# A change to a kernel

A Trainium2 kernel in raw Bass. Each change is traced through the code before it is run; then its result is given, and at the end why.

## The inputs

From the reference program:

~~~python
kernel_name = 'mk_adaln_ffn_d1_seqx_r4_5d9366'
~~~

The reference program's inputs, by name, type and shape:

~~~text
x: float32 [8, 256, 256]
cond_256: float32 [8, 64]
L0_cond_q_right: float32 [4, 64]
L0_cond_spectral_gate: float32 [1, 1, 1, 64]
L0_ffn_router_w: float32 [256, 8]
L0_ffn_router_b: float32 [8]
L0_ffn_w1: float32 [8, 256, 2048]
L0_ffn_b1: float32 [8, 2048]
L0_ffn_w2: float32 [8, 1024, 256]
L0_ffn_b2: float32 [8, 256]
~~~

## The kernel

This version passes the check below. Parts that the changes do not touch are left out, as marked.

~~~python
import concourse.bass as bass
from concourse import mybir
from contextlib import ExitStack
def adaln_moe_ffn_kernel(nc, x, cond, q_right, gate, router_w, router_b, w1, b1, w2, b2, out):
    F32 = mybir.dt.float32
    F32R = mybir.dt.float32r
    BF16 = mybir.dt.bfloat16
    F16 = mybir.dt.float16
    I32 = mybir.dt.int32
    ALU = mybir.AluOpType
    ACT = mybir.ActivationFunctionType
    AX = mybir.AxisListType
    P = 128
    BATCH, SEQ, DIM = x.shape
    TOK = BATCH * SEQ
    NB = TOK // P
    NE = router_w.shape[1]
    HID = w2.shape[1]
    QC = 4
    COLS = 32
    GROUPS = P // COLS
    QD = DIM // QC
    KH = DIM // P
    JH = QD // KH
    NC = HID // P
    ITEM = 512
    NSUB = ITEM // P
    SIZES = (224, 272, 336, 512)
    BLOCKS = [(size + P - 1) // P for size in SIZES]
    WIDTH = {blocks: max(size for size, b in zip(SIZES, BLOCKS) if b == blocks) for blocks in BLOCKS}
    TURNED = 3
    SPARE = TOK // ITEM - 1
    TAB = NE + SPARE
    UNIT = 1024
    W1U = KH * 2 * HID // UNIT
    W2U = HID // P * DIM // UNIT
    CPU1 = NC // W1U
    RING = 3
    CARRIED = NC + 1 - RING
    YB = 3
    CONSTS = 9
    SIG_RING = 4
    BIG = 4096
    EPS = 1e-8
    x_flat = x.rearrange("b s d -> (b s) d")
    out_flat = out.rearrange("b s d -> (b s) d")
    x_rows = nc.dram_tensor("x_rows", (TOK, 2 * DIM), F32, kind="Internal").ap()
    ctx = ExitStack()
    with ctx:
        def sb(name, cols, dt=F32, rows=P):
            return ctx.enter_context(nc.sbuf_tensor(name, [rows, cols], dt))
        def ps(name, cols=512):
            return ctx.enter_context(nc.psum_tensor(name, [P, cols], F32))
        def sem(name):
            return ctx.enter_context(nc.semaphore(name))
        w1_raw = sb("w1_raw", W1U * UNIT)
        w2_raw = sb("w2_raw", W2U * UNIT)
        w1_hi = sb("w1_hi", W1U * UNIT, F32R)
        w1_lo = sb("w1_lo", W1U * UNIT, F32R)
# ... lines 60 to 64 left out
        x_tok = x_own[:, :].rearrange("p (n d) -> p n d", n=NB)
        sig = arena[:, 0:SIG_RING * ITEM].rearrange("p (c t) -> p c t", c=SIG_RING)
        u32 = arena[:, SIG_RING * ITEM:8 * ITEM].rearrange("p (c t) -> p c t", c=8 - SIG_RING)
        x_turn = sb("x_turn", NB * DIM)
        x_t = x_turn[:, :].rearrange("p (k t) -> p k t", k=KH)
        u_hi = sb("u_hi", NC * ITEM, F32R)
        u_lo = sb("u_lo", NC * ITEM, F32R)
        xr_hi = sb("xr_hi", KH * ITEM, F32R)
        xr_lo = sb("xr_lo", KH * ITEM, F32R)
        work = sb("work", NB * P)
        logits_t = sb("logits_t", ITEM)
        ROW = 2 * DIM
        pairs = [x_turn[:, 0:NSUB * ROW], x_turn[:, NSUB * ROW:2 * NSUB * ROW], x_own[:, 0:NSUB * ROW]]
        b_t = sb("b_t", P + KH * NE)
        b1_t = b_t[:, 0:P]
        b2_t = b_t[:, P:P + KH * NE]
        yt = sb("yt", KH * ITEM)
        scratch = sb("scratch", 1280)
        g_idx = sb("g_idx", TAB * NSUB, I32)
        s_idx = sb("s_idx", TAB * NSUB, I32)
        ctrl = sb("ctrl", 2 + TAB, I32)
        ident = sb("ident", P)
        iota = sb("iota", P)
        lower = sb("lower", P, BF16)
        ones16 = sb("ones16", P, BF16)
        ones = sb("ones", P)
        tok_1 = sb("tok_1", NB)
        sizes = sb("sizes", len(SIZES) - 1)
        table_warm = sb("table_warm", 1)
        rev = sb("rev", NE)
        spare_at = sb("spare_at", NE)
        mask_j = sb("mask_j", JH)
        mask_c = sb("mask_c", QC)
        taken = [0]
        def early(rows, cols):
            taken[0] += cols
            return scratch[0:rows, taken[0] - cols:taken[0]]
        q_rows = sb("q_rows", QD, rows=13)
        b1_rows = early(P, P)
        b2_rows = early(KH * NE, P)
        sgn_l = early(P, 64)
        sgn_r = early(P, 64)
        q_rep = early(13, KH * P)
        qv = sb("qv", KH * 16)
# ... lines 109 to 120 left out
        rb_rows = sb("rb_rows", 1)
        still = sb("still", ITEM, BF16)
        still32 = sb("still32", ITEM)
        mx = sb("mx", NB)
        rank = sb("rank", NB, I32)
        in_row = sb("in_row", NE, BF16)
        e_from = sb("e_from", NB)
        oh = sb("oh", NB * NE, BF16)
        sm = sb("sm", 8 * NE)
# ... lines 130 to 144 left out
        def part(a, at, cols):
            return a[:, at:at + cols]
        TS = TAB * NSUB
        eq, cum, pos = (part(work, a * NB * NE, NB * NE) for a in range(3))
        slot_oh = part(work, 4 * NB * NE, NB * P // 2).bitcast(F16).rearrange("p (n r) -> p n r", n=NB)
        FX = NE * NSUB
# ... lines 151 to 156 left out
        xk_ps = pair[RING - 1]
        turn_ps = pair[0] + pair[1]
        early_ps, late_ps = y_half
# ... lines 160 to 197 left out
        idx_spare_summed = sem("idx_spare_summed")
        moved_ready = sem("moved_ready")
        s_idx_ready = sem("s_idx_ready")
        ctrl_ready = sem("ctrl_ready")
        rot_x_ready = sem("rot_x_ready")
        x_rot_done = sem("x_rot_done")
        x_rows_written = sem("x_rows_written")
        w1_hi_done = [sem(f"w1_hi_done{u}") for u in range(W1U)]
        w1_split = [sem(f"w1_split{u}") for u in range(W1U)]
        w2_hi_done = sem("w2_hi_done")
        w2_split = sem("w2_split")
        gathered = [sem(f"gathered{s}") for s in range(NSUB)]
        x_part_written = sem("x_part_written")
        xg_turned = sem("xg_turned")
        x_rest_turned = sem("x_rest_turned")
        xr_hi_done = [sem(f"xr_hi_done{k}") for k in range(KH)]
        xr_lo_done = [sem(f"xr_lo_done{k}") for k in range(KH)]
        g_done = sem("g_done")
        a_done = sem("a_done")
        sig_done = [sem(f"sig_done{c}") for c in range(NC)]
        pair_free = [sem(f"pair_free{c}") for c in range(NC)]
        u_hi_done = sem("u_hi_done")
        u_lo_done = [sem(f"u_lo_done{c}") for c in range(NC)]
        half_done = [sem(f"half_done{h}") for h in range(KH)]
        yt_set = sem("yt_set")
        yt_done = [sem(f"yt_done{h}") for h in range(KH)]
        y_turned = sem("y_turned")
        last_added = sem("last_added")
        y_done = sem("y_done")
        scattered = [sem(f"scattered{b}") for b in range(YB)]
        block = ctx.enter_context(nc.Block(no_gpsimd_drain=True))
        w1_v = w1.rearrange("e (m k) f -> e k m f", k=KH)
        w2_v = w2.rearrange("e (h c p) d -> e h p c d", h=W2U, p=P)
        def f_size(w):
            return w & 7
        def f_expert(w):
            return (w >> 4) & (NE - 1)
        def raw_unit(u):
            return w1_raw[:, :].rearrange("p (b u f) -> p u b f", b=2 * KH, u=W1U)[:, u]
        def unit_of(w, u):
            return w[:, u * UNIT:(u + 1) * UNIT].rearrange("p (b f) -> p b f", b=2 * KH)
        def load_last(eng):
            return eng.value_load(ctrl[0:1, 0:1], min_val=NE - 1, max_val=TAB - 1)
        def if_blocks(eng, word, body):
            with eng.If(f_size(word) < BLOCKS.index(3)):
                body(2)
            with eng.Else():
                with eng.If(f_size(word) < BLOCKS.index(4)):
                    body(3)
                with eng.Else():
                    body(4)
        def word_register(eng, name):
            return eng.alloc_register(name)
        def load_word(eng, register, i):
            eng.reg_load(register, ctrl[0:1, 1 + i:2 + i])
        def this_word(eng, register):
            return eng.snap(register, min_val=0, max_val=127)
        def spare_expert(eng, i):
            return f_expert(eng.value_load(ctrl[0:1, 1 + i:2 + i], min_val=0, max_val=127))
        def buffer_of(i):
            return i % YB if i < NE else 0
        def wrapped(c, i):
            return i + (2 if c >= CARRIED else 1)
        @block.sync
        def _(sp):
# ... lines 263 to 268 left out
            def load_w1(e, k):
                sp.dma_start(w1_raw[:, k * 2 * HID:(k + 1) * 2 * HID], w1_v[e, k]).then_inc(w1_loaded[k], 16)
            def load_w2(e, h):
                dst = w2_raw[:, h * UNIT:(h + 1) * UNIT].rearrange("p (c d) -> p c d", d=DIM)
                sp.dma_start(dst, w2_v[e, h]).then_inc(w2_loaded[h], 16)
            def load_tile(i, e):
                for u in range(W1U):
                    sp.wait_ge(w1_split[u], i)
                for k in range(KH):
                    load_w1(e, k)
                for h in range(W2U):
                    sp.wait_ge(w2_split, i)
                    load_w2(e, h)
# ... lines 282 to 292 left out
            for e in range(1, NE):
                load_tile(e, e)
            sp.wait_ge(ctrl_ready, 1)
            last_tile = load_last(sp)
            for i in range(NE, TAB):
                with sp.If(last_tile >= i):
                    load_tile(i, spare_expert(sp, i))
        @block.gpsimd
        def _(pool):
            nc.gpsimd.memset(rb_rows[:, :], 0.0).then_inc(pool_chain, 1)
            nc.gpsimd.memset(ones[:, :], 1.0).then_inc(pool_chain, 1)
            nc.gpsimd.memset(ones16[:, :], 1.0).then_inc(pool_chain, 1)
            nc.gpsimd.memset(sgn_l[:, :], 0.0).then_inc(pool_chain, 1)
            nc.gpsimd.memset(sgn_r[:, :], 0.0).then_inc(pool_chain, 1)
            pool.wait_ge(pool_chain, 5)
            nc.gpsimd.affine_select(out=ident[:, :], in_=ones[:, :], compare_op=ALU.is_equal, fill=0.0,
                                    base=0, pattern=[[-1, P]], channel_multiplier=1).then_inc(consts_ready, 1)
            left = ((1, -1, -1, -1), (1, 1, -1, 1), (1, 1, 1, -1), (1, -1, 1, 1))
            right = ((1, -1, -1, -1), (1, 1, 1, -1), (1, -1, 1, 1), (1, 1, -1, 1))
            for a in range(QC):
                for b in range(QC):
                    m = a ^ b
                    conj = 1 if m == 0 else -1
                    nc.gpsimd.memset(sgn_l[:, a * 16 + b * 4 + m:a * 16 + b * 4 + m + 1], float(left[a][b]))
                    last = nc.gpsimd.memset(sgn_r[:, a * 16 + b * 4 + m:a * 16 + b * 4 + m + 1],
                                            float(right[a][b] * conj))
            last.then_inc(consts_ready, 1)
            nc.gpsimd.iota(iota[:, :], pattern=[[1, P]], base=0, channel_multiplier=0,
                           allow_small_or_imprecise_dtypes=True).then_inc(consts_ready, 1)
            nc.gpsimd.iota(iota16[:, :], pattern=[[1, P]], base=0, channel_multiplier=0,
                           allow_small_or_imprecise_dtypes=True).then_inc(consts_ready, 1)
            nc.gpsimd.iota(tok_1[:, :], pattern=[[1, NB]], base=1, channel_multiplier=NB,
                           allow_small_or_imprecise_dtypes=True).then_inc(consts_ready, 1)
            nc.gpsimd.affine_select(out=lower[:, :], in_=ones16[:, :], compare_op=ALU.is_ge, fill=0.0,
                                    base=-1, pattern=[[1, P]], channel_multiplier=-1).then_inc(consts_ready, 1)
            nc.gpsimd.iota(spare_at[:, :], pattern=[[-1, NE]], base=NE - 1, channel_multiplier=0,
                           allow_small_or_imprecise_dtypes=True).then_inc(consts_ready, 1)
            for a in range(3):
                last = nc.gpsimd.memset(sums[a][:, :], 0.0)
            last.then_inc(consts_ready, 1)
            for m, size in enumerate(SIZES[:-1]):
                last = nc.gpsimd.memset(sizes[:, m:m + 1], float(size))
            last.then_inc(consts_ready, 1)
            nc.gpsimd.memset(yt[:, :], 0.0).then_inc(yt_set, 1)
            row_bound = pool.to_reg(TOK - 1)
            links = [5]
            def link(ins):
                links[0] += 1
                ins.then_inc(pool_chain, 1)
                pool.wait_ge(pool_chain, links[0])
            G = nc.gpsimd
            of_token_en = of_token[:, :].rearrange("p (e n) -> p e n", n=NB)
            pool.wait_ge(consts_ready, CONSTS)
            pool.wait_ge(cnt_ready, 1)
            for m in range(SPARE):
                last = G.tensor_single_scalar(over[:, m * NE:(m + 1) * NE], cnt, float((m + 1) * ITEM), ALU.is_gt)
            link(last)
            link(G.tensor_tensor(til, over[:, 0:NE], over[:, NE:2 * NE], ALU.add))
            link(G.tensor_tensor(til, til, over[:, 2 * NE:3 * NE], ALU.add))
            G.tensor_tensor(spare_from, spare_at[:, :], til, ALU.subtract)
            for step, (a, b) in zip((1, 2, 4), ((0, 1), (1, 2), (2, 1))):
                link(G.tensor_tensor(sums[b][:, 4:4 + NE], sums[a][:, 4:4 + NE], sums[a][:, 4 - step:4 + NE - step], ALU.add))
            pool.sem_inc(spare_ready, 1)
            link(G.tensor_tensor(delta, spare_end, spare_from, ALU.add))
            link(G.tensor_tensor(of_token_en, oh[:, :].rearrange("p (e n) -> p e n", n=NB),
                                 delta.unsqueeze(2).to_broadcast([P, NE, NB]), ALU.mult))
            for half in (4 * NB, 2 * NB):
                link(G.tensor_tensor(of_token[:, 0:half], of_token[:, 0:half], of_token[:, half:2 * half], ALU.add))
            link(G.tensor_tensor(moved[:, :], of_token[:, 0:NB], of_token[:, NB:2 * NB], ALU.add))
            pool.sem_inc(moved_ready, 1)
            def gather(i):
                for s in range(NSUB):
                    nc.gpsimd.indirect_dma_start(
                        out=pairs[buffer_of(i)][:, s * ROW:(s + 1) * ROW], out_offset=None, in_=x_rows,
                        in_offset=bass.IndirectOffsetOnAxis(ap=g_idx[:, i * NSUB + s:i * NSUB + s + 1], axis=0),
                        bounds_check=row_bound, oob_is_err=False).then_inc(gathered[s], 16)
            def wait_gathered(i):
                for s in range(NSUB):
                    pool.wait_ge(gathered[s], (i + 1) * 16)
# ... lines 372 to 374 left out
            def scatter_block(i, s):
                nc.gpsimd.indirect_dma_start(
                    out=out_flat,
                    out_offset=bass.IndirectOffsetOnAxis(ap=s_idx[:, i * NSUB + s:i * NSUB + s + 1], axis=0),
                    in_=pairs[buffer_of(i)][:, s * ROW + DIM:(s + 1) * ROW], in_offset=None,
                    bounds_check=row_bound, oob_is_err=False).then_inc(scattered[i % YB], 16)
            def scatter(i):
                pool.wait_ge(y_done, i + 2)
                for s in range(NSUB):
                    scatter_block(i, s)
            def wait_scattered(i):
                pool.wait_ge(scattered[i % YB], (i // YB + 1) * NSUB * 16)
            gather(0)
            pool.wait_ge(s_idx_ready, 1)
            for i in range(NE):
# ... lines 390 to 398 left out
                else:
                    pool.wait_ge(ctrl_ready, 1)
                    last_tile = load_last(pool)
                    word_at = word_register(pool, "word_at")
                    load_word(pool, word_at, NE - 1)
            def end_blocks(blocks):
                for s in range(blocks):
                    pool.wait_ge(last_added, s + 1)
                    scatter_block(NE - 1, s)
                for i in range(NE - YB, NE - 1):
                    wait_scattered(i)
                pool.wait_ge(scattered[(NE - 1) % YB], ((NE - 1) // YB * NSUB + blocks) * 16)
# ... lines 411 to 422 left out
        def _(act):
# ... lines 424 to 437 left out
            def w1_hi_part(i, u):
                for k in range(KH):
                    act.wait_ge(w1_loaded[k], (i + 1) * 16)
                if i > 0:
                    act.wait_ge(a_done, (i - 1) * NC + CPU1 * (u + 1))
                nc.scalar.activation(unit_of(w1_hi, u), raw_unit(u), ACT.Copy)\
                    .then_inc(w1_hi_done[u], 1)
            def w2_hi_part(i):
                for h in range(W2U):
                    act.wait_ge(w2_loaded[h], (i + 1) * 16)
                if i > 0:
                    act.wait_ge(half_done[KH - 1], i)
                nc.scalar.activation(w2_hi[:, :], w2_raw[:, :], ACT.Copy).then_inc(w2_hi_done, 1)
            act.wait_ge(rb_loaded, GROUPS * 16)
            for half in range(2):
                cols = slice(2 * P * half, 2 * P * (half + 1))
                act.wait_ge(logits_t_ready, half + 1)
                nc.scalar.activation(logits_t[:, cols], xk_ps[half][:, cols], ACT.Identity, bias=rb_rows[:, 0:1])\
                    .then_inc(logits_t_done, 1)
            for b in range(NB // 2):
                act.wait_ge(rot_x_ready, b + 1)
                nc.scalar.activation(x_rot[:, 2 * b:2 * b + 2, :], turn_ps[b % 4][:, :].rearrange("p (n d) -> p n d", n=2),
                                     ACT.Copy).then_inc(x_rot_done, 1)
            act.wait_ge(b1_turned, 1)
            nc.scalar.activation(b_t[:, :], early_ps[:, 0:P + KH * NE], ACT.Copy).then_inc(b1_t_done, 1)
            for u in range(W1U):
                w1_hi_part(0, u)
            for h in range(KH):
                act.sem_inc(yt_done[h], 1)
            act.sem_inc(sig_done[NC - 2], 1)
            act.sem_inc(sig_done[NC - 1], 1)
            nc.scalar.activation(table_warm[:, :], ones[:, 0:1], ACT.Sigmoid)
            def split_x(i, n):
                if n > TURNED * P:
                    act.wait_ge(x_rest_turned, i + 1)
                for k in range(KH):
                    act.wait_ge(xg_turned, i * KH + (k + 1))
                    nc.scalar.activation(xr_hi[:, k * ITEM:k * ITEM + n], xk_ps[k][:, 0:n], ACT.Copy)\
                        .then_inc(xr_hi_done[k], 1)
            def gates(i, e, c, n):
                act.wait_ge(g_done, i * NC + (c + 1))
                if c >= SIG_RING:
                    act.wait_ge(pair_free[c - SIG_RING], wrapped(c - SIG_RING, i))
                elif i > 0:
                    act.wait_ge(pair_free[c + SIG_RING], wrapped(c + SIG_RING, i - 1))
                else:
                    act.wait_ge(x_rows_written, NB // 2 * 16)
                nc.scalar.activation(sig[:, c % SIG_RING, 0:n], pair[c % RING][1][:, 0:n], ACT.Sigmoid,
                                     bias=b1_t[:, bass.ds(e * (2 * NC) + (NC + c), 1)]).then_inc(sig_done[c], 1)
            def hi_u(i, c, n):
                act.wait_ge(pair_free[c], wrapped(c, i))
                nc.scalar.activation(u_hi[:, c * ITEM:c * ITEM + n], u32[:, c % (8 - SIG_RING), 0:n], ACT.Copy)\
                    .then_inc(u_hi_done, 1)
            FIRST = WIDTH[NSUB - 1]
            def biased(i, e, h, first, cols, done=None):
                act.wait_ge(half_done[h], i + 1)
                put = nc.scalar.activation(yt[:, h * ITEM + first:h * ITEM + cols], y_half[h][:, first:cols], ACT.Identity,
                                           bias=b2_t[:, bass.ds(e * KH + h, 1)])
                if done is not None:
                    put.then_inc(done, 1)
            def biased_rest(i, e, n):
                if n > FIRST:
                    for h in range(KH):
                        biased(i, e, h, FIRST, n)
            def gate_tile(i, e, n):
# ... lines 503 to 518 left out
                if i >= NE - 1:
                    for h in range(KH):
                        biased(i, e, h, 0, FIRST, yt_done[h])
            act.wait_ge(ctrl_ready, 1)
            last_tile = load_last(act)
            word_at = word_register(act, "word_at")
# ... lines 525 to 534 left out
        def _(dve):
            count = [0]
            def link(ins):
                count[0] += 1
                ins.then_inc(dve_chain, 1)
                dve.wait_ge(dve_chain, count[0])
            V = nc.vector
# ... lines 542 to 560 left out
            link(V.tensor_reduce(n3[:, :, 1], s3[:, :, 8:12], AX.X, ALU.add))
            V.tensor_scalar(nrm[:, 0:4], nrm[:, 0:4], EPS, None, ALU.add).then_inc(sums_ready, 1)
            dve.wait_ge(consts_ready, 2)
            ml = mats[:, 0:KH * 16].rearrange("p (k e) -> p k e", k=KH)
            mr = mats[:, KH * 16:2 * KH * 16].rearrange("p (k e) -> p k e", k=KH)
            p4 = prod[:, :].rearrange("p (k e m) -> p k e m", k=KH, m=QC)
            def signed(sgn, r0):
                for k in range(KH):
                    last = V.tensor_tensor(p4[:, k], sgn[:, :].rearrange("p (e m) -> p e m", m=QC),
                                           q3[:, k, r0:r0 + 4].unsqueeze(1).to_broadcast([P, 16, QC]), ALU.mult)
                return last
# ... lines 572 to 600 left out
            def spread(cf, mat, ready):
                c3 = cf[:, :].rearrange("p (k c) -> p k c", k=KH)
                link(V.tensor_tensor(c3, c3, nrm[:, 0:2].unsqueeze(2).to_broadcast([P, KH, QC]), ALU.mult))
                for k in range(KH):
                    V.tensor_tensor(mat[:, k * P:(k + 1) * P].rearrange("p (c j) -> p c j", c=QC),
                                    mask_j[:, :].unsqueeze(1).to_broadcast([P, QC, JH]),
                                    c3[:, k].unsqueeze(2).to_broadcast([P, QC, JH]), ALU.mult).then_inc(ready, 1)
            spread(coef_t, rot_t, rot_t_ready)
            spread(coef, rot, rot_ready)
            dve.wait_ge(wr_turned, 1)
            V.tensor_copy(wr_rot[:, :].rearrange("p (k e) -> p k e", k=KH)[:, :, 0:NE],
                          late_ps[:, 256:256 + KH * NE].rearrange("p (k e) -> p k e", k=KH)).then_inc(wr_ready, 1)
            dve.wait_ge(x_turned, NB // 2)
            V.tensor_copy(x_t[:, 1, 3 * 512:4 * 512], turn_ps[3][:, :]).then_inc(x_t_done_v, 1)
            dve.wait_ge(consts_ready, CONSTS)
            V.tensor_scalar(rev[:, :], iota[:, 0:NE], -1.0, float(NE), ALU.mult, ALU.add)
            def w1_lo_part(i, u):
                dve.wait_ge(w1_hi_done[u], i + 1)
                V.tensor_tensor(unit_of(w1_lo, u), raw_unit(u), unit_of(w1_hi[:, :].bitcast(F32), u), ALU.subtract)\
                    .then_inc(w1_split[u], 1)
            def w2_lo_part(i):
                dve.wait_ge(w2_hi_done, i + 1)
                V.tensor_tensor(w2_lo[:, :], w2_raw[:, :],
                                w2_hi[:, :].bitcast(F32), ALU.subtract).then_inc(w2_split, 1)
            en = "p (e n) -> p e n"
            ne = "p (e n) -> p n e"
# ... lines 627 to 639 left out
            with nc.allow_low_precision("counts up to 16"):
                V.tensor_reduce(in_row[:, :], oh_en, AX.X, ALU.add).then_inc(in_row_ready, 1)
            def slot_one_hot(n):
                V.tensor_scalar(slot_oh[:, n, :], iota16[:, :], r_f[:, n:n + 1], tok_1[:, n:n + 1],
                                ALU.is_equal, ALU.mult).then_inc(slots_ready, 1)
            rows_before = xk_ps[1][:, 0:NE]
            totals = xk_ps[1][:, NE:2 * NE]
# ... lines 647 to 658 left out
            V.tensor_copy(r_f[:, :], slot_r[:, :])
            V.tensor_single_scalar(q_at[:, :], slot_q[:, :], 1.0, ALU.mult)
            link(V.tensor_scalar(past[:, :], slot_q[:, :], float(NSUB), float(BIG), ALU.is_ge, ALU.mult))
            link(V.tensor_tensor(q_at[:, :], q_at[:, :], e_from[:, :], ALU.add))
            slot_one_hot(0)
            link(V.tensor_tensor(q_fixed[:, :], q_at[:, :], past[:, :], ALU.add))
            def subtile_one_hot(to, first, count, at):
                return V.tensor_tensor(to[:, :].rearrange("p (n q) -> p n q", n=NB),
                                       iota16[:, first:first + count].unsqueeze(1).to_broadcast([P, NB, count]),
                                       at[:, :].unsqueeze(2).to_broadcast([P, NB, count]), ALU.is_equal)
            subtile_one_hot(q_oh, 0, FX, q_fixed).then_inc(q_oh_ready, 1)
            for n in range(1, NB):
                slot_one_hot(n)
            dve.wait_ge(moved_ready, 1)
            link(V.scalar_tensor_tensor(q_spare[:, :], past[:, :], float(NSUB) / BIG, moved[:, :], ALU.mult, ALU.mult))
            link(V.tensor_tensor(q_spare[:, :], q_spare[:, :], q_at[:, :], ALU.add))
            def indices(idx_ps, at, count):
                cols = slice(at, at + count)
                first = V.tensor_scalar(g_idx[:, cols], idx_ps, -1.0, 0.0, ALU.add, ALU.max)
                if at == 0:
                    first.then_inc(idx_ready, 1)
                link(V.tensor_scalar(idx_f[:, cols], idx_ps, 0.0, float(BIG), ALU.is_equal, ALU.mult))
                return V.scalar_tensor_tensor(s_idx[:, cols], idx_ps, -1.0, idx_f[:, cols], ALU.add, ALU.add)
            dve.wait_ge(idx_summed, 1)
            indices(early_ps[:, 0:FX], 0, FX)
            subtile_one_hot(q_oh_spare, FX, TS - FX, q_spare).then_inc(q_oh_spare_ready, 1)
            dve.wait_ge(spare_ready, 1)
            MORE = len(SIZES) - 1
            steps = sm[:, 6 * NE:7 * NE]
            bigger = ct[:, 0:NE * MORE].rearrange("p (e m) -> p e m", m=MORE)
            link(V.tensor_tensor(bigger, cnt.unsqueeze(2).to_broadcast([P, NE, MORE]),
                                 sizes[:, :].unsqueeze(1).to_broadcast([P, NE, MORE]), ALU.is_gt))
            link(V.tensor_reduce(steps, bigger, AX.X, ALU.add))
            before = ct[:, 0:SPARE * NE].rearrange("p (j e) -> p j e", e=NE)
            owner = sm[:, 7 * NE:7 * NE + SPARE]
            link(V.tensor_tensor(before, spare_end.unsqueeze(1).to_broadcast([P, SPARE, NE]),
                                 iota[:, 0:SPARE].unsqueeze(2).to_broadcast([P, SPARE, NE]), ALU.is_le))
            link(V.tensor_reduce(owner, before, AX.X, ALU.add))
            link(V.tensor_scalar(owner, owner, float(NE - 1), 16.0, ALU.min, ALU.mult))
            V.tensor_scalar(ctrl[:, 0:1], spare_end[:, NE - 1:NE], float(NE - 1), None, ALU.add)
            V.tensor_copy(ctrl[:, 1:1 + NE], steps)
            V.tensor_scalar(ctrl[:, 1 + NE:1 + TAB], owner, float(MORE), None, ALU.add)
            V.memset(ctrl[:, 1 + TAB:2 + TAB], 0).then_inc(ctrl_ready, 1)
            dve.wait_ge(idx_spare_summed, 1)
            indices(turn_ps[0][:, 0:TS - FX], FX, TS - FX).then_inc(s_idx_ready, 1)
            def split_x(i, n):
                for k in range(KH):
                    part_k = slice(k * ITEM, k * ITEM + n)
                    dve.wait_ge(xr_hi_done[k], i + 1)
                    V.tensor_tensor(xr_lo[:, part_k], xk_ps[k][:, 0:n], xr_hi[:, part_k].bitcast(F32), ALU.subtract)\
                        .then_inc(xr_lo_done[k], 1)
            def gated(i, e, c, n):
                dve.wait_ge(a_done, i * NC + (c + 1))
                dve.wait_ge(sig_done[c], wrapped(c, i))
                V.scalar_tensor_tensor(u32[:, c % (8 - SIG_RING), 0:n], pair[c % RING][0][:, 0:n], b1_t[:, bass.ds(e * (2 * NC) + c, 1)],
                                       sig[:, c % SIG_RING, 0:n], ALU.add, ALU.mult).then_inc(pair_free[c], 1)
            def lo_u(i, c, n):
                dve.wait_ge(u_hi_done, i * NC + (c + 1))
                at = c * ITEM
                V.tensor_tensor(u_lo[:, at:at + n], u32[:, c % (8 - SIG_RING), 0:n],
                                u_hi[:, at:at + n].bitcast(F32), ALU.subtract).then_inc(u_lo_done[c], 1)
            def rows_of(i, first, count):
                return (pairs[buffer_of(i)].rearrange("p (s k h d) -> p s k h d", s=NSUB, k=2, h=KH)[:, first:first + count, 1],
                        y_ps[:, :].rearrange("p (h s d) -> p s h d", h=KH, s=NSUB)[:, first:first + count])
            def add_rows(i):
                for s in range(NSUB):
                    dve.wait_ge(gathered[s], (i + 1) * 16)
                dve.wait_ge(y_turned, i + 1)
                rows, y = rows_of(i, 0, NSUB)
                V.tensor_tensor(rows, y, rows, ALU.add).then_inc(y_done, 1)
            def add_last(i, blocks):
                for s in range(blocks):
                    dve.wait_ge(gathered[s], (i + 1) * 16)
                dve.wait_ge(y_turned, i + 1)
                for s in range(blocks):
                    rows, y = rows_of(i, s, 1)
                    V.tensor_tensor(rows[:, 0], y[:, 0], rows[:, 0], ALU.add).then_inc(last_added, 1)
                dve.wait_ge(last_added, blocks)
                dve.sem_inc(y_done, 1)
# ... lines 738 to 768 left out
            w1_lo_part(0, 1)
            dve.wait_ge(ctrl_ready, 1)
            last_tile = load_last(dve)
            word_at = word_register(dve, "word_at")
# ... lines 773 to 783 left out
        def _(pe):
            T = nc.tensor
            def keep_warm(out, times):
                for _ in range(times):
                    T.matmul(out[:, :], still[:, 0:P], still[:, :], start=True, stop=True)
            def keep_warm_long(out, times):
                for _ in range(times):
                    T.matmul(out[:, :], still32[:, 0:P], still32[:, :], start=True, stop=True)
            visited_from = {}
            def visit(line):
                visited_from[line] = nc.cur_bb
                pe.br(f"landing{line}")
                nc.switch_bb(f"back{line}", parent=visited_from[line])
            def landing(line):
                here = nc.cur_bb
                pe.br(f"past{line}")
                nc.switch_bb(f"landing{line}", parent=visited_from[line])
                pe.nop()
                pe.br(f"back{line}")
                nc.switch_bb(f"past{line}", parent=here)
# ... lines 804 to 813 left out
            for f in range(NB // 2):
# ... lines 815 to 823 left out
                if f == 4:
                    pe.wait_ge(wr_loaded, 16)
                    pe.wait_ge(rot_t_ready, KH)
                    for k in range(KH):
                        last = T.matmul(late_ps[:, 256 + k * NE:256 + (k + 1) * NE], rot_t[:, k * P:(k + 1) * P],
                                        wr[:, k * NE:(k + 1) * NE], start=True, stop=True)
                    last.then_inc(wr_turned, 1)
            def logits(half):
                for k in range(KH):
                    tokens = x_t[:, k, half * 8 * P:(half + 1) * 8 * P].rearrange("p (j a t) -> p a j t", j=2, a=GROUPS)
                    for a in range(GROUPS):
                        last = T.matmul(xk_ps[half][a * COLS:(a + 1) * COLS, half * 2 * P:(half + 1) * 2 * P],
                                        wr_rot[:, k * COLS:(k + 1) * COLS], tokens[:, a],
                                        start=(k == 0), stop=(k == KH - 1))
                last.then_inc(logits_t_ready, 1)
# ... lines 839 to 843 left out
            logits(1)
            def rotate_blocks(b):
                if b >= 4:
                    pe.wait_ge(x_rot_done, b - 3)
                for n in (2 * b, 2 * b + 1):
                    for k in range(KH):
                        at = (n % 2) * DIM + k * P
                        last = T.matmul(turn_ps[b % 4][:, at:at + P], x_t[:, k, n * P:(n + 1) * P],
                                        rot[:, k * P:(k + 1) * P], start=True, stop=True)
                last.then_inc(rot_x_ready, 1)
            pe.wait_ge(rot_ready, KH)
            rotate_blocks(0)
            for g in range(NB // GROUPS):
                if g == 2:
                    visit(3)
                pe.wait_ge(logits_t_done, g // 2 + 1)
                last = T.transpose(late_ps[:, g * P:(g + 1) * P], logits_t[:, g * P:(g + 1) * P], ident[:, :])
            last.then_inc(logits_ready, 1)
            rotate_blocks(1)
            pe.wait_ge(consts_ready, CONSTS)
            pe.wait_ge(in_row_ready, 1)
            T.matmul(xk_ps[1][:, 0:NE], lower[:, :], in_row[:, :], start=True, stop=True)
            T.matmul(xk_ps[1][:, NE:2 * NE], ones16[:, :], in_row[:, :], start=True, stop=True).then_inc(ranks_ready, 1)
            for b in range(2, NB // 2):
                rotate_blocks(b)
                if b == 5:
                    visit(4)
            pe.wait_ge(b1_loaded, 16)
            pe.wait_ge(b2_loaded, 16)
            T.transpose(early_ps[:, 0:P], b1_rows[:, :], ident[:, :])
            T.matmul(early_ps[:, P:P + KH * NE], b2_rows[:, :], ident[0:KH * NE, 0:KH * NE], start=True, stop=True)\
                .then_inc(b1_turned, 1)
            landing(1)
            pe.wait_ge(b1_t_done, 1)
            pe.wait_ge(q_oh_ready, 1)
            for n in range(NB):
                pe.wait_ge(slots_ready, n + 1)
                last = T.matmul(early_ps[:, 0:FX], slot_oh[:, n, :], q_oh[:, n * FX:(n + 1) * FX],
                                start=(n == 0), stop=(n == NB - 1))
            last.then_inc(idx_summed, 1)
            visit(5)
            pe.wait_ge(still32_set, 1)
            pe.wait_ge(q_oh_spare_ready, 1)
            pe.wait_ge(x_rot_done, NB // 2)
            for n in range(NB):
                last = T.matmul(turn_ps[0][:, 0:TS - FX], slot_oh[:, n, :], q_oh_spare[:, n * (TS - FX):(n + 1) * (TS - FX)],
                                start=(n == 0), stop=(n == NB - 1))
            last.then_inc(idx_spare_summed, 1)
            keep_warm_long(late_ps, 2)
            pe.wait_ge(ctrl_ready, 1)
            last_tile = load_last(pe)
            visit(6)
            keep_warm_long(late_ps, 2)
            SPECIAL = len(SIZES)
            LANDING_AT = {(0, 7): 3, (1, 2): 4, (2, 3): 6}
            LEFT = 3
            word_reg = pe.alloc_register("word_reg")
            size_reg = pe.alloc_register("size_reg")
            left_reg = pe.alloc_register("left_reg")
            tile_reg = pe.alloc_register("tile_reg")
            held_reg = pe.alloc_register("held_reg")
            buffer_reg = pe.alloc_register("buffer_reg")
            rest_reg = pe.alloc_register("rest_reg")
            at1 = pe.alloc_register("at1")
            next16 = pe.alloc_register("next16")
            def reg(register, top):
                return pe.snap(register, min_val=0, max_val=top)
            pe.reg_load(word_reg, ctrl[0:1, 1:2])
            pe.reg_mov(size_reg, f_size(reg(word_reg, 127)))
            pe.reg_mov(left_reg, SPECIAL << (LEFT * (NE - 1)))
            for i in range(1, NE):
                pe.reg_load(word_reg, ctrl[0:1, 1 + i:2 + i])
                pe.reg_mov(left_reg, reg(left_reg, 1 << 30) + f_size(reg(word_reg, 127)) * (1 << (LEFT * (i - 1))))
                if i == NE // 2:
                    keep_warm_long(late_ps, 1)
            pe.reg_mov(tile_reg, 0)
            pe.reg_mov(held_reg, NE)
            pe.reg_mov(buffer_reg, 1)
            pe.reg_mov(rest_reg, 0)
            pe.reg_mov(at1, 1)
            pe.reg_mov(next16, 32)
            pe.wait_ge(yt_set, 1)
            def turn(subs, i16=next16, end=True, buffer=0):
                for s in subs:
                    pe.wait_ge(gathered[s], i16)
                    for k in range(KH):
                        at = s * ROW + k * P
                        last = T.transpose(xk_ps[k][:, s * P:(s + 1) * P], pairs[buffer][:, at:at + P], ident[:, :])
                        if end and s == subs[-1]:
                            last.then_inc(xg_turned, 1)
            def turn_rest(i16):
                tile = reg(tile_reg, TAB)
                mine = tile - YB * ((tile * 11) >> 5)
                buffer = pe.snap(mine - mine * (tile >> LEFT), min_val=0, max_val=YB - 1)
                pe.wait_ge(gathered[NSUB - 1], i16)
                for b in range(YB):
                    with pe.If(buffer == b):
                        for k in range(KH):
                            at = (NSUB - 1) * ROW + k * P
                            last = T.transpose(xk_ps[k][:, (NSUB - 1) * P:NSUB * P], pairs[b][:, at:at + P], ident[:, :])
                        last.then_inc(x_rest_turned, 1)
            def turn_back(subs):
                for h in range(KH):
                    for s in subs:
                        last = T.transpose(y_half[h][:, s * P:(s + 1) * P], yt[:, h * ITEM + s * P:h * ITEM + (s + 1) * P],
                                           ident[:, :])
                return last
            def turn_back_rows(blocks):
                for h in range(KH):
                    pe.wait_ge(yt_done[h], at1)
                turn_back(range(blocks)).then_inc(y_turned, 1)
            def turn_back_rest():
                for h in range(KH):
                    pe.wait_ge(yt_done[h], at1)
                turn_back(range(TURNED, NSUB))
            def landing_behind(line):
                nc.switch_bb(f"landing{line}", parent=visited_from[line])
                pe.nop()
                pe.br(f"back{line}")
            def first_product(size):
                n = SIZES[size]
                for c in range(NC):
                    if c == 1:
                        with pe.If(reg(rest_reg, 1) > 0):
                            turn_back_rest()
                    if c == 2:
# ... lines 970 to 979 left out
                        def w_part(w, k):
                            at = (c // CPU1) * UNIT + k * 512 + ag * 256 + (c % CPU1) * P
                            return w[:, at:at + P]
# ... lines 983 to 1048 left out
            def by_size(size, low, high):
                if low == high:
                    if low == SPECIAL - 1:
                        with pe.If(size >= SPECIAL):
                            here = nc.cur_bb
                            pe.br("special")
# ... lines 1055 to 1067 left out
            nc.switch_bb("special", parent=begin)
            tile = reg(tile_reg, TAB)
            turn_back_rows(NSUB)
            with pe.If(last_tile < tile):
                here = nc.cur_bb
                pe.br("done")
                nc.switch_bb("behind_done", parent=here)
            pe.reg_load(word_reg, ctrl[0:1, bass.ds(tile + 1, 1)])
            pe.reg_mov(size_reg, f_size(reg(word_reg, 127)))
            pe.reg_mov(left_reg, SPECIAL)
            pe.reg_mov(held_reg, NE)
            pe.reg_mov(rest_reg, 0)
            pe.br("start")
            nc.switch_bb("start", parent=begin)
            first16 = pe.to_reg(reg(tile_reg, TAB) * 16 + 16)
            for s in range(TURNED - 1):
                turn((s,), first16, end=False)
            keep_warm_long(late_ps, 1)
            turn((TURNED - 1,), first16)
            keep_warm(late_ps, 3)
            pe.br("top")
            landing_behind(2)
            nc.switch_bb("top", parent=begin)
            by_size(reg(size_reg, SPECIAL), 0, SPECIAL - 1)
            pe.br("done")
            nc.switch_bb("done", parent=begin)
_INS = ['x', 'cond_256', 'L0_cond_q_right', 'L0_cond_spectral_gate', 'L0_ffn_router_w', 'L0_ffn_router_b',
        'L0_ffn_w1', 'L0_ffn_b1', 'L0_ffn_w2', 'L0_ffn_b2']
_OUTS = [((8, 256, 256), 'float32')]
def kernel(**inputs):
    import numpy as _np
    import concourse.bacc as _bacc
    from concourse import mybir as _mybir
    from concourse.bass_utils import run_bass_kernel_spmd as _run
    nc = _bacc.Bacc("TRN2", target_bir_lowering=False, num_devices=1)
    arrays, args = {}, []
    for name in _INS:
        a = _np.ascontiguousarray(inputs[name])
        arrays[f"in_{name}_dram"] = a
        args.append(nc.dram_tensor(f"in_{name}_dram", a.shape, _mybir.dt.from_np(a.dtype), kind="ExternalInput").ap())
    for i, (shape, dtype) in enumerate(_OUTS):
        dt = _mybir.dt.from_np(_np.dtype(dtype))
        args.append(nc.dram_tensor(f"out_{i}_dram", shape, dt, kind="ExternalOutput").ap())
    adaln_moe_ffn_kernel(nc, *args)
    r = _run(nc, [arrays], core_ids=[0])
    got = tuple(r.results[0][f"out_{i}_dram"] for i in range(len(_OUTS)))
    return got[0]
~~~

## The check

Each version is built for the chip and then run in the instruction-level simulator with its race detector on. The run must end, and the outputs must be finite and agree with the reference within bounds. A version can fail by a data race, a semaphore race, a deadlock, NaN or inf, wrong values, a read of memory that it has not written, or a refusal by the build. The simulator fills memory that was never written with NaN and refuses most reads of bytes that still belong to an earlier tile.

## Change 1, to the kernel above

~~~diff
--- before.py
+++ after.py
@@ -29,6 +29,7 @@
     BLOCKS = [(size + P - 1) // P for size in SIZES]
     WIDTH = {blocks: max(size for size, b in zip(SIZES, BLOCKS) if b == blocks) for blocks in BLOCKS}
     TURNED = 3
+    BEGUN = (TURNED - 1) * P
     SPARE = TOK // ITEM - 1
     TAB = NE + SPARE
     UNIT = 1024
@@ -41,6 +42,8 @@
     CONSTS = 9
     SIG_RING = 4
     BIG = 4096
+    LEFT = 3
+    SPECIAL = len(SIZES)
     EPS = 1e-8
     x_flat = x.rearrange("b s d -> (b s) d")
     out_flat = out.rearrange("b s d -> (b s) d")
@@ -82,7 +85,7 @@
         scratch = sb("scratch", 1280)
         g_idx = sb("g_idx", TAB * NSUB, I32)
         s_idx = sb("s_idx", TAB * NSUB, I32)
-        ctrl = sb("ctrl", 2 + TAB, I32)
+        ctrl = sb("ctrl", 3 + TAB, I32)
         ident = sb("ident", P)
         iota = sb("iota", P)
         lower = sb("lower", P, BF16)
@@ -90,6 +93,7 @@
         ones = sb("ones", P)
         tok_1 = sb("tok_1", NB)
         sizes = sb("sizes", len(SIZES) - 1)
+        places = sb("places", NE)
         table_warm = sb("table_warm", 1)
         rev = sb("rev", NE)
         spare_at = sb("spare_at", NE)
@@ -210,6 +214,8 @@
         x_part_written = sem("x_part_written")
         xg_turned = sem("xg_turned")
         x_rest_turned = sem("x_rest_turned")
+        x_begun = sem("x_begun")
+        x_hi_begun = [sem(f"x_hi_begun{k}") for k in range(KH)]
         xr_hi_done = [sem(f"xr_hi_done{k}") for k in range(KH)]
         xr_lo_done = [sem(f"xr_lo_done{k}") for k in range(KH)]
         g_done = sem("g_done")
@@ -330,6 +336,8 @@
             for a in range(3):
                 last = nc.gpsimd.memset(sums[a][:, :], 0.0)
             last.then_inc(consts_ready, 1)
+            for e in range(NE):
+                nc.gpsimd.memset(places[:, e:e + 1], float(1 << (LEFT * (e - 1))) if e > 0 else 0.0)
             for m, size in enumerate(SIZES[:-1]):
                 last = nc.gpsimd.memset(sizes[:, m:m + 1], float(size))
             last.then_inc(consts_ready, 1)
@@ -470,9 +478,16 @@
             def split_x(i, n):
                 if n > TURNED * P:
                     act.wait_ge(x_rest_turned, i + 1)
+                first = 0
+                if i == 0 and n > BEGUN:
+                    first = BEGUN
+                    for k in range(KH):
+                        act.wait_ge(x_begun, k + 1)
+                        nc.scalar.activation(xr_hi[:, k * ITEM:k * ITEM + first], xk_ps[k][:, 0:first], ACT.Copy)\
+                            .then_inc(x_hi_begun[k], 1)
                 for k in range(KH):
                     act.wait_ge(xg_turned, i * KH + (k + 1))
-                    nc.scalar.activation(xr_hi[:, k * ITEM:k * ITEM + n], xk_ps[k][:, 0:n], ACT.Copy)\
+                    nc.scalar.activation(xr_hi[:, k * ITEM + first:k * ITEM + n], xk_ps[k][:, first:n], ACT.Copy)\
                         .then_inc(xr_hi_done[k], 1)
             def gates(i, e, c, n):
                 act.wait_ge(g_done, i * NC + (c + 1))
@@ -691,6 +706,7 @@
             link(V.tensor_reduce(steps, bigger, AX.X, ALU.add))
             before = ct[:, 0:SPARE * NE].rearrange("p (j e) -> p j e", e=NE)
             owner = sm[:, 7 * NE:7 * NE + SPARE]
+            left = sm[:, 7 * NE + SPARE:7 * NE + SPARE + 1]
             link(V.tensor_tensor(before, spare_end.unsqueeze(1).to_broadcast([P, SPARE, NE]),
                                  iota[:, 0:SPARE].unsqueeze(2).to_broadcast([P, SPARE, NE]), ALU.is_le))
             link(V.tensor_reduce(owner, before, AX.X, ALU.add))
@@ -698,14 +714,25 @@
             V.tensor_scalar(ctrl[:, 0:1], spare_end[:, NE - 1:NE], float(NE - 1), None, ALU.add)
             V.tensor_copy(ctrl[:, 1:1 + NE], steps)
             V.tensor_scalar(ctrl[:, 1 + NE:1 + TAB], owner, float(MORE), None, ALU.add)
-            V.memset(ctrl[:, 1 + TAB:2 + TAB], 0).then_inc(ctrl_ready, 1)
+            V.memset(ctrl[:, 1 + TAB:2 + TAB], 0)
+            link(V.tensor_tensor(places[:, :], places[:, :], steps, ALU.mult))
+            link(V.tensor_reduce(left, places[:, :], AX.X, ALU.add))
+            V.tensor_scalar(ctrl[:, 2 + TAB:3 + TAB], left, float(SPECIAL << (LEFT * (NE - 1))), None, ALU.add)\
+                .then_inc(ctrl_ready, 1)
             dve.wait_ge(idx_spare_summed, 1)
             indices(turn_ps[0][:, 0:TS - FX], FX, TS - FX).then_inc(s_idx_ready, 1)
             def split_x(i, n):
+                first = 0
+                if i == 0 and n > BEGUN:
+                    first = BEGUN
+                    for k in range(KH):
+                        begun_k = slice(k * ITEM, k * ITEM + first)
+                        dve.wait_ge(x_hi_begun[k], 1)
+                        V.tensor_tensor(xr_lo[:, begun_k], xk_ps[k][:, 0:first], xr_hi[:, begun_k].bitcast(F32), ALU.subtract)
                 for k in range(KH):
-                    part_k = slice(k * ITEM, k * ITEM + n)
+                    part_k = slice(k * ITEM + first, k * ITEM + n)
                     dve.wait_ge(xr_hi_done[k], i + 1)
-                    V.tensor_tensor(xr_lo[:, part_k], xk_ps[k][:, 0:n], xr_hi[:, part_k].bitcast(F32), ALU.subtract)\
+                    V.tensor_tensor(xr_lo[:, part_k], xk_ps[k][:, first:n], xr_hi[:, part_k].bitcast(F32), ALU.subtract)\
                         .then_inc(xr_lo_done[k], 1)
             def gated(i, e, c, n):
                 dve.wait_ge(a_done, i * NC + (c + 1))
@@ -860,11 +887,12 @@
                 last = T.transpose(late_ps[:, g * P:(g + 1) * P], logits_t[:, g * P:(g + 1) * P], ident[:, :])
             last.then_inc(logits_ready, 1)
             rotate_blocks(1)
+            rotate_blocks(2)
             pe.wait_ge(consts_ready, CONSTS)
             pe.wait_ge(in_row_ready, 1)
             T.matmul(xk_ps[1][:, 0:NE], lower[:, :], in_row[:, :], start=True, stop=True)
             T.matmul(xk_ps[1][:, NE:2 * NE], ones16[:, :], in_row[:, :], start=True, stop=True).then_inc(ranks_ready, 1)
-            for b in range(2, NB // 2):
+            for b in range(3, NB // 2):
                 rotate_blocks(b)
                 if b == 5:
                     visit(4)
@@ -894,9 +922,7 @@
             last_tile = load_last(pe)
             visit(6)
             keep_warm_long(late_ps, 2)
-            SPECIAL = len(SIZES)
             LANDING_AT = {(0, 7): 3, (1, 2): 4, (2, 3): 6}
-            LEFT = 3
             word_reg = pe.alloc_register("word_reg")
             size_reg = pe.alloc_register("size_reg")
             left_reg = pe.alloc_register("left_reg")
@@ -910,12 +936,7 @@
                 return pe.snap(register, min_val=0, max_val=top)
             pe.reg_load(word_reg, ctrl[0:1, 1:2])
             pe.reg_mov(size_reg, f_size(reg(word_reg, 127)))
-            pe.reg_mov(left_reg, SPECIAL << (LEFT * (NE - 1)))
-            for i in range(1, NE):
-                pe.reg_load(word_reg, ctrl[0:1, 1 + i:2 + i])
-                pe.reg_mov(left_reg, reg(left_reg, 1 << 30) + f_size(reg(word_reg, 127)) * (1 << (LEFT * (i - 1))))
-                if i == NE // 2:
-                    keep_warm_long(late_ps, 1)
+            pe.reg_load(left_reg, ctrl[0:1, 2 + TAB:3 + TAB])
             pe.reg_mov(tile_reg, 0)
             pe.reg_mov(held_reg, NE)
             pe.reg_mov(buffer_reg, 1)
@@ -923,14 +944,14 @@
             pe.reg_mov(at1, 1)
             pe.reg_mov(next16, 32)
             pe.wait_ge(yt_set, 1)
-            def turn(subs, i16=next16, end=True, buffer=0):
+            def turn(subs, i16=next16, done=xg_turned, buffer=0):
                 for s in subs:
                     pe.wait_ge(gathered[s], i16)
                     for k in range(KH):
                         at = s * ROW + k * P
                         last = T.transpose(xk_ps[k][:, s * P:(s + 1) * P], pairs[buffer][:, at:at + P], ident[:, :])
-                        if end and s == subs[-1]:
-                            last.then_inc(xg_turned, 1)
+                        if done is not None and s == subs[-1]:
+                            last.then_inc(done, 1)
             def turn_rest(i16):
                 tile = reg(tile_reg, TAB)
                 mine = tile - YB * ((tile * 11) >> 5)
@@ -1081,8 +1102,8 @@
             nc.switch_bb("start", parent=begin)
             first16 = pe.to_reg(reg(tile_reg, TAB) * 16 + 16)
             for s in range(TURNED - 1):
-                turn((s,), first16, end=False)
-            keep_warm_long(late_ps, 1)
+                turn((s,), first16, x_begun if s == TURNED - 2 else None)
+                keep_warm_long(late_ps, 1)
             turn((TURNED - 1,), first16)
             keep_warm(late_ps, 3)
             pe.br("top")
~~~

### Trace

1. The diff, hunk by hunk.
 - Constants: `BEGUN` = 256; `LEFT` = 3 and `SPECIAL` = 4 move up.
 - `ctrl` grows by one column, and `places` (NE floats) is new.
 - Semaphores `x_begun` and `x_hi_begun[k]` are new.
 - Pool gains NE memsets of `places`.
 - ACT `split_x` gains an early part for tile 0, columns 0:256 of `xk_ps[k]` into `xr_hi`.
 - DVE computes `left` in `sm` and stores it in `ctrl`; its `split_x` gains the same early part, into `xr_lo`.
 - PE moves `rotate_blocks(2)` earlier, loads `left_reg` directly, gives `turn` a `done` semaphore, and runs a keep-warm after each of the first two turns.

2. Sizes. TOK is 2048, so NB = 16 and SPARE = 3. The two halvings `(4 * NB, 2 * NB)` plus the final add give NE = 8 and TAB = 11. `ctrl` has 14 columns, and `ctrl[:, 13:14]` is the last. `left` is `sm` column 59 of 64, after `owner` at 56:59. Both are in bounds.

3. Is the packed word exact? `places` holds 0, 1, 8, ..., 8^6 = 262144. `steps` is at most 3, so the sum is at most 3 × 299593 = 898779. Adding 4 << 21 = 8388608 gives 9287387, below 2^24. The Trainium skill's VectorE page gives fp32 compute as exact for integers below 2^24. The removed loop added `f_size(word) * 8^(i-1)` for i = 1..7, and entry 0 contributes zero here. The values agree.

4. Are `places` and `left` ordered? The `places` memsets precede the `sizes` memsets, and the last of those increments `consts_ready`. Each core's share is memset in order and the increment needs all cores. DVE waits `consts_ready >= CONSTS` before this block. The product and the reduction are each wrapped in `link`, and `steps` was linked. `ctrl_ready` sits on the final write, behind the other `ctrl` writes on the in-order DVE queue and two later links. PE reads column 13 after `pe.wait_ge(ctrl_ready, 1)`. This closes.

5. Does the moved `rotate_blocks(2)` lack a wait? It writes `turn_ps[2]` and has b < 4, so no `x_rot_done` wait belongs to it. Blocks 0 and 1 already run after `rot_ready`. The loop from 3 keeps `b - 3` correct: block 4 waits for 1, block 7 for 4. ACT consumes blocks by `rot_x_ready` in the same order. The ranks matmuls use `xk_ps[1]`, which is `pair[2]`, apart from `turn_ps`. No cycle appears. The x_t input waits in the lines before `logits(1)` are left out.

6. Does the earlier keep-warm in "start" overwrite late data? "start" is also entered from "special", after `turn_back_rows(NSUB)` has filled `late_ps`. The first keep-warm now follows the turn of s = 0, which waits `gathered[0] >= first16`. Formerly it followed s = 1. `gather` issues all four subtiles in one call after the same Pool waits, so the ordering inherited from those waits is unchanged. The Pool lines for spare tiles are partly left out. At tile 0 nothing printed still reads `late_ps`.

7. Semaphore counts. In "start", s = 1 increments `x_begun` once per k: 1 then 2 at tile 0, and two more per spare tile. ACT waits `k + 1` only for i == 0. Counts only rise, and a spare tile follows tile 0's work. `xg_turned` still rises by KH per tile. A tile 0 of n = 224 skips the early part, harmlessly.

8. Do the split columns cover the whole tile? With n = 336 the early part covers 0:256 and the rest 256:336. PE's later waits on `xr_hi_done` and `xr_lo_done` come from the second instructions on in-order ACT and DVE queues. Coverage is complete.

9. Does the early read share a bank with PE's next write? `xk_ps = pair[RING - 1]`; each tensor is 512 fp32 columns, one 2 KiB bank. PE runs: turn s = 0 into columns 0:128, keep-warm, turn s = 1 into 128:256 with `x_begun`, keep-warm on `late_ps`, then `turn((TURNED - 1,), first16)` into columns 256:384 of `xk_ps[0]` and `xk_ps[1]`. That last turn waits only `gathered[2]`.
 - For n = 336, ACT passes `act.wait_ge(x_begun, 1)` and reads `xk_ps[0][:, 0:256]`. No PE wait lies between `x_begun` and the s = 2 transpose that names ACT.
 - The columns are disjoint but bank and quadrants are equal, and the PSUM page of the Trainium skill says a TensorE write colliding with a ScalarE or VectorE read in one bank × quadrant is an error even at disjoint columns.
 - DVE's new read after `x_hi_begun[k]` is equally unordered against that transpose.

10. Does any line restore the order? With n = 512, `act.wait_ge(x_rest_turned, i + 1)` precedes the early part, and the rest is turned after s = 2, so on that path the s = 2 write is ordered before the early reads. With n = 224 the early part is skipped. The 336 path (225 to 336 tokens for expert 0, around the mean of 2048 / 8 = 256) stays open. The keep-warm gives delay, not an order. Before the change ACT waited `xg_turned`, put on the s = 2 transposes, and so read only after the bank was written.

11. A second pair: DVE's early read of `xk_ps[0][:, 0:256]` and ACT's later read of `xk_ps[0][:, 256:336]`. ACT waits only `xg_turned` there, so the two reads of one bank are also unordered. The write against the reads is the stronger fault.

12. Weighing. The packed word, the moved rotation and the counters close. The open place is PE's s = 2 transpose into the bank that ACT and DVE already read for tile 0. It depends on expert 0 taking the three-block path, the likeliest size, and on the check treating disjoint columns of one bank as a conflict. The forecast is a PSUM bank conflict, with real doubt on those two conditions.

Verdict before the run: it fails with a data race (chance of passing: 42 in 100).

### Result

The version failed with a data race.

~~~text
PsumBankConflict: PSUM bank conflict (core 0): Activation READ(a2_ps) and the earlier PE WRITE(a2_ps) both use PSUM bank 4, partitions 0-31, and nothing orders them: the earlier instruction is PE instruction #145 and engine Activation is only synchronized with PE instructions through #142.
Prior Instruction I-5278 :  PE Matmult wait:S[gathered2]>=R[PE_tmp_5267] out=[dt.float32@a2_ps_set+256:[[512, 128], [1, 128]]] in=[dt.float32@ident_set:[[128, 128], [1, 128]], dt.float32@x_turn_set+1024:[[4096, 128], [1, 128]]] start_tensor_calc=True stop_tensor_calc=True is_transpose=True tile_size=(128, 128) tile_position=(0, 0)  update:S[xg_turned]++1
Current Instruction I-735 : ACT Activation wait:S[x_begun]>=1 out=[dt.float32r@xr_hi_set:[[1024, 128], [1, 256]]] in=[dt.float32@a2_ps_set:[[512, 128], [1, 256]], 0, 1, 0] func=ActivationFunctionType.Copy  update:S[x_hi_begun0]++1
~~~

## Trying a fix

Steps 9 to 11 found it. Activation I-735 reads `a2_ps` columns 0:256, bank 4, after `x_begun`; PE I-5278, #145, writes at +256 waiting only `gathered2`. ACT is ordered only through #142. PE must wait for early reads, without deadlocking the 224 or 512 path.

~~~diff
--- before.py
+++ after.py
@@ -216,4 +216,5 @@
         x_rest_turned = sem("x_rest_turned")
         x_begun = sem("x_begun")
+        x_lo_begun = sem("x_lo_begun")
         x_hi_begun = [sem(f"x_hi_begun{k}") for k in range(KH)]
         xr_hi_done = [sem(f"xr_hi_done{k}") for k in range(KH)]
@@ -477,6 +478,4 @@
             nc.scalar.activation(table_warm[:, :], ones[:, 0:1], ACT.Sigmoid)
             def split_x(i, n):
-                if n > TURNED * P:
-                    act.wait_ge(x_rest_turned, i + 1)
                 first = 0
                 if i == 0 and n > BEGUN:
@@ -486,4 +485,6 @@
                         nc.scalar.activation(xr_hi[:, k * ITEM:k * ITEM + first], xk_ps[k][:, 0:first], ACT.Copy)\
                             .then_inc(x_hi_begun[k], 1)
+                if n > TURNED * P:
+                    act.wait_ge(x_rest_turned, i + 1)
                 for k in range(KH):
                     act.wait_ge(xg_turned, i * KH + (k + 1))
@@ -729,5 +730,9 @@
                         begun_k = slice(k * ITEM, k * ITEM + first)
                         dve.wait_ge(x_hi_begun[k], 1)
-                        V.tensor_tensor(xr_lo[:, begun_k], xk_ps[k][:, 0:first], xr_hi[:, begun_k].bitcast(F32), ALU.subtract)
+                        V.tensor_tensor(xr_lo[:, begun_k], xk_ps[k][:, 0:first], xr_hi[:, begun_k].bitcast(F32), ALU.subtract)\
+                            .then_inc(x_lo_begun, 1)
+                elif i == 0:
+                    for k in range(KH):
+                        dve.sem_inc(x_lo_begun, 1)
                 for k in range(KH):
                     part_k = slice(k * ITEM + first, k * ITEM + n)
@@ -1105,4 +1110,5 @@
                 turn((s,), first16, x_begun if s == TURNED - 2 else None)
                 keep_warm_long(late_ps, 1)
+            pe.wait_ge(x_lo_begun, KH)
             turn((TURNED - 1,), first16)
             keep_warm(late_ps, 3)
~~~

DVE's early reads follow ACT's, so PE's wait for `x_lo_begun` orders both before the s = 2 writes; `xg_turned` then orders ACT's later reads too. The 224 path still counts KH, spare tiles find it reached, and the 512 path takes its early part before `x_rest_turned`. The remaining risks are one more semaphore, a deadlock through left-out lines before `split_x`, and a second fault that the first one hid. Chance of passing: 86 in 100.

The patched version passed the check.

The run confirms that the patched version passes; it was not run on a chip. The patch cures the fault: PE waits for both early reads. It gives up the overlap of that early part with the s = 2 transposes, and on the 224 path PE waits for DVE though nothing is read early. The first message shows the early part at work for tile 0, which points to the three-block path, so the patch's 224 path and its later `x_rest_turned` wait on the 512 path rest on reading the code. That nothing in left-out lines before `split_x` deadlocks was a guess, which this run bears out only for the path that it took.

## Why change 1 failed

The Trainium skill's PSUM page gives the rule: accesses of two engines are kept apart by bank and quadrant, not by address. Before the change, ACT's first read of each `xk_ps[k]` waited `xg_turned`, put on that k's s = 2 transpose, and DVE's read waited for ACT's.

A chip would be harmed if the accesses overlap: the same page gives an error and mostly wrong data for a TensorE write against a ScalarE read. The keep-warm matmuls only delay the write.

The trace in hindsight. Steps 9 and 10 decided it and hold; the message names their exact pair.

The result settles both doubts of step 12. The three-block path is reached, since the 224 path skips the early part and on the four-block path ACT would first wait `x_rest_turned` and likely be synchronized with PE past #145. Disjoint columns of one bank count as a conflict. Expert 0's token count is not printed; step 12's "likeliest size" is a guess. Steps 5 and 6 rested partly on left-out lines; the patched version keeps both the moved rotation and the earlier keep-warm, and passes.

Step 11's second pair, DVE's early read against ACT's later read, is closed in the patched version: ACT waits `xg_turned`, which follows PE's wait for `x_lo_begun`. Whether the checker would report that pair by itself was not run.

To carry over. When a reader of a PSUM tile is moved ahead of the tile's last write, check every later access by another engine to the same bank and quadrant, not the same columns, and look for a wait that holds that access until the read is done.
